# A change to a kernel

A Trainium2 kernel in raw Bass. Each change is traced through the code before it is run; then its result is given, and at the end why.

## The inputs

The reference program's inputs, by name, type and shape:

~~~text
x: float32 [8, 64, 512]
ctx_1024: float32 [8, 1601, 512]
itok_BxS_8_8191: int32 [8, 64]
itok_BxS2_1_8191: int32 [8, 1601]
mask_BxSxS2_if1: int32 [8, 64, 1601]
L0_xattn_W_q: float32 [512, 512]
L0_xattn_W_k: float32 [512, 512]
L0_xattn_W_v: float32 [512, 512]
L0_xattn_W_o: float32 [512, 512]
L0_attn_ln1_g: float32 [512]
L0_attn_ln1_b: float32 [512]
L0_attn_ln2_g: float32 [512]
L0_attn_ln2_b: float32 [512]
L0_attn_time_mix_k: float32 [512]
L0_attn_time_mix_v: float32 [512]
L0_attn_time_mix_r: float32 [512]
L0_attn_time_decay: float32 [512]
L0_attn_time_first: float32 [512]
L0_attn_Wk: float32 [512, 512]
L0_attn_Wv: float32 [512, 512]
L0_attn_Wr: float32 [512, 512]
L0_attn_Wo: float32 [512, 512]
L0_attn_cmix_k: float32 [512]
L0_attn_cmix_r: float32 [512]
L0_attn_Wck: float32 [2048, 512]
L0_attn_Wcv: float32 [512, 2048]
L0_attn_Wcr: float32 [512, 512]
L0_ffn_gate_W: float32 [512, 8]
L0_ffn_gate_b: float32 [8]
L0_ffn_W1: float32 [8, 512, 1024]
L0_ffn_b1: float32 [8, 1024]
L0_ffn_W2: float32 [8, 1024, 512]
L0_ffn_b2: float32 [8, 512]
L0_ffn_ln_gamma: float32 [512]
L0_ffn_ln_beta: float32 [512]
L1_xattn_Wq_c: float32 [512, 512]
L1_xattn_bq_c: float32 [512]
L1_xattn_Wk_s: float32 [512, 512]
L1_xattn_bk_s: float32 [512]
L1_xattn_Wv_s: float32 [512, 512]
L1_xattn_bv_s: float32 [512]
L1_xattn_Wq_s: float32 [512, 512]
L1_xattn_bq_s: float32 [512]
L1_xattn_Wk_c: float32 [512, 512]
L1_xattn_bk_c: float32 [512]
L1_xattn_Wv_c: float32 [512, 512]
L1_xattn_bv_c: float32 [512]
L1_xattn_Wg: float32 [512, 1024]
L1_xattn_bg: float32 [512]
L1_attn_W_in: float32 [512, 1024]
L1_attn_conv_w: float32 [1024, 1, 4]
L1_attn_conv_b: float32 [1024]
L1_attn_W_x: float32 [1024, 64]
L1_attn_W_dt: float32 [32, 1024]
L1_attn_b_dt: float32 [1024]
L1_attn_A_log: float32 [1024, 16]
L1_attn_D: float32 [1024]
L1_attn_W_out: float32 [1024, 512]
L1_ffn_router_w: float32 [8, 512]
L1_ffn_up_proj: float32 [8, 512, 1024]
L1_ffn_down_proj: float32 [8, 512, 512]
~~~

## The kernel

This version passes the check below. Parts that the changes do not touch are left out, as marked.

~~~python
from contextlib import ExitStack, contextmanager
import numpy as np
import concourse.bass as bass
from concourse import mybir
F32 = mybir.dt.float32
F16 = mybir.dt.float16
I32 = mybir.dt.int32
U32 = mybir.dt.uint32
ALU = mybir.AluOpType
ACT = mybir.ActivationFunctionType
AX_X = mybir.AxisListType.X
P = 128
B, S, D = 8, 64, 512
S2 = 1601
N = B * S
# ... lines 16 to 31 left out
for _name, _n in [("ln1_g", 4), ("ln1_b", 4), ("ln2_g", 4), ("ln2_b", 4), ("mix_k", 4), ("mix_v", 4), ("mix_r", 4),
                  ("decay", 4), ("first", 4), ("cmix_k", 4), ("cmix_r", 4), ("bq_c", 4), ("bk_s", 4), ("bv_s", 4),
                  ("bq_s", 4), ("bk_c", 4), ("bg", 4), ("conv_w", 32), ("conv_b", 8), ("b_dt", 8), ("A_log", 128),
# ... lines 35 to 52 left out
class Chain(Side):
    def __init__(self, eng, sem):
        super().__init__()
        self.eng, self.sem = eng, sem
    def done(self, ins):
        ins.then_inc(self.sem, 1)
        self.n += 1
    def wait(self):
        self.eng.wait_ge(self.sem, self.off + self.n)
    def link(self, ins):
        self.done(ins)
        self.wait()
class Ring:
# ... lines 66 to 79 left out
    def empty(self, ins):
        ins.then_inc(self.emptied, 1)
        self.takes.n += 1
def perceiver_kernel(nc, t, stages="ABCDEF"):
    with ExitStack() as ctx:
        def sb(name, shape, dt=F32):
            return ctx.enter_context(nc.sbuf_tensor(name, shape, dt))
        def sem(name):
            return ctx.enter_context(nc.semaphore(name))
        ps = ctx.enter_context(nc.psum_tensor("ps", [P, 8, 512], F32))
# ... lines 90 to 95 left out
        arena = sb("arena", [P, 27800])
        def col(name):
            a, n = COLS[name]
            return cols[:, a:a + n]
        def row(name, n=512):
            return rows[:, ROWS[name]:ROWS[name] + n]
        ident = col("ident")
# ... lines 103 to 116 left out
        def stat(n):
            v = small[:, sm[0]:sm[0] + n]
            sm[0] += n
            assert sm[0] <= 512
            return v
        def flat(v):
            return v.rearrange("p c n -> p (c n)")
# ... lines 124 to 144 left out
        a_wq = flat(a_S)[:, 0:C * D].rearrange("p (c n) -> p c n", c=C)
# ... lines 146 to 148 left out
        a_qpos = stat(1)
        a_mx, a_nm, a_rs, a_rd = stat(4), stat(8), stat(8), stat(8)
        SPLIT_AT = (1, 2, 3, 4)
        W_UP, P_UP = 64.0, 1024.0
# ... lines 153 to 160 left out
        b_w, b_omk = stat(4), stat(20)
# ... lines 162 to 170 left out
        c_h1, c_h2, c_e, c_rows = (ar.take(4 * P, 4) for _ in range(4))
# ... lines 172 to 193 left out
        c_sum, c_w, c_nmx = stat(4), stat(8), stat(4)
        c_tl, c_tend, c_tst, c_place = stat(8), stat(8), stat(8), stat(1)
        c_slot = stat(8).rearrange("p (k t) -> p k t", k=2)
# ... lines 197 to 200 left out
        d_Vc = ar.take(NT * D, NT)
        d_S = ar.take(S2)[0:S]
        d_PT = ar.take(KT_TILES * S, KT_TILES)
        d_qk_b = ar.take(C * S, C)
        d_sel = ar.take(C * P, C)
        d_P2 = ar.take(S)
        d_P2_all = ar.take(B * S, B)
        d_P2T = ar.take(NT * P, NT)
        d_bqk = ar.take(N)[0:1]
        d_ones = ar.take(P)[0:1]
        d_ctx = wbuf[:, 0, 0:KT_TILES * D].rearrange("p (c n) -> p c n", c=KT_TILES)
        d_pc = hn[0:S, 0:B * D].rearrange("p (b d) -> p b d", b=B)
        d_pcT, d_c2s, d_s2c, d_gate = d_qkT, d_qcT, d_kcT, d_g2T
        d_qbk, d_qb1, d_nm, d_rs, d_rd = stat(8), stat(1), stat(2), stat(2), stat(2)
        ar = Carve()
        e_xv, e_dx, e_de = (ar.take(8 * N, 8) for _ in range(3))
        G = 4
        e_dA, e_h, e_hC = (ar.take(2 * G * N, 2) for _ in range(3))
        e_wx = ar.take(512, 8)
        e_wdt = ar.take(DI)
        e_ssm = ar.take(N)
# ... lines 222 to 228 stand in the diff
        slot_in = [sem("slot0_in"), sem("slot1_in")]
        slot_free, kt_free, brows_free = sem("slot_free"), sem("kt_free"), sem("brows_free")
        ringV = Ring([0, 1, 2, 3], sem("vector_bank_filled"), sem("vector_bank_emptied"))
        ringS = Ring([4, 5, 6, 7], sem("scalar_bank_filled"), sem("scalar_bank_emptied"))
        dve_done, pool_done = sem("dve_done"), sem("pool_done")
        ln_var, ln_std, ln_rows = sem("ln_var"), sem("ln_std"), sem("ln_rows")
        ctx_in, ctxn_in = sem("ctx_in"), sem("ctxn_in")
        stage_in = [sem("stage0_in"), sem("stage1_in")]
        w_hi, w_split, ctx_hi, ctx_split, hi_made = (sem("w_hi"), sem("w_split"), sem("ctx_hi"), sem("ctx_split"),
                                                     sem("hi_made"))
        pos_in = sem("pos_in")
        bias_made = [sem("even_bias_made"), sem("odd_bias_made")]
        qbd_made = sem("qbd_made")
        row_max, probs_made = sem("row_max"), sem("probs_made")
        stage_w_in = sem("stage_w_in")
        mix_half, mix_made, eps_made = sem("mix_half"), sem("mix_made"), sem("eps_made")
        wkv_arg, wkv_exp, wkv_made, sq_made = sem("wkv_arg"), sem("wkv_exp"), sem("wkv_made"), sem("sq_made")
        gate_arg, gate_exp, oh_made = sem("gate_arg"), sem("gate_exp"), sem("oh_made")
        diag_made, split_made = sem("diag_made"), sem("split_made")
        gather_made, out_split, scattered = sem("gather_made"), sem("out_split"), sem("scattered")
        shifted = sem("shifted")
# ... lines 250 to 260 stand in the diff
                                                     sem("y_made"))
        waits_passed = sem("waits_passed")
        def held(eng):
            eng.sem_inc(waits_passed, 1)
        rows_summed = sem("rows_summed")
        y_taken, picked, inputs_made = sem("y_taken"), sem("picked"), sem("inputs_made")
        SLOTS = ([("A", 0, 4), ("B", 1, 4), ("B", 2, 4), ("B", 3, 4)] + [("C", 4 + e, 2) for e in range(2 * TILES_C)]
                 + [("D", 26, 4), ("D", 27, 4), ("E", 28, 2)] + [("F", 29 + e, 2) for e in range(TILES_F)])
        filled_at, so_far = {}, [0, 0]
        for st, n, transfers in SLOTS:
            if st in stages:
                so_far[n % 2] += 16 * transfers
            filled_at[n] = so_far[n % 2]
        ctx0, probs0 = (16, B * PAIRS) if "A" in stages else (0, 0)
        marks = {}
        w_in_E = 16 * (("B" in stages) + 2 * ("C" in stages) + 2)
        w_in_F = 16 * (("B" in stages) + 2 * ("C" in stages) + 2 * ("E" in stages) + 1)
        block = ctx.enter_context(nc.Block())
        @block.tensor
        def _(pe):
            fillsV, fillsS = ringV.fills, ringS.fills
            def group(ring, out, pairs, waits=None):
# ... lines 283 to 557 left out
            def stage_c():
                turn("C", h_tok)
                all_emptied(ringV)
                router(col("gate_W"))
# ... lines 562 to 580 left out
            def stage_f():
                turn("F", h_tok)
                all_emptied(ringV)
                router(col("router"))
# ... lines 585 to 595 left out
            def stage_d():
# ... lines 597 to 609 left out
                group(ringV, lambda k: ps[0:1, k, :], [(col("bq_s")[:, c:c + 1], d_kcT[:, c, :]) for c in range(C)])
                for b in range(B):
                    group(ringV, lambda k: ps[0:S, k, 0:1],
                          [(d_qcT[:, c, S * b:S * (b + 1)], col("bk_s")[:, c:c + 1]) for c in range(C)])
# ... lines 614 to 617 left out
                pe.wait_ge(d_vectors, 1)
# ... lines 619 to 660 left out
                for i in range(NT):
                    group(ringS, lambda k: ps[:, k, 0:S], [(flat(d_P2_all)[:, P * i:P * (i + 1)], col("interp"))])
# ... lines 663 to 681 left out
                def gated_rows(c):
                    pe.wait_ge(gated_made, c + 1)
                    bank = ringV.claim(pe)
                    for i in range(NT):
                        mm = nc.tensor.transpose(ps[:, bank, P * i:P * (i + 1)], d_gate[:, c, P * i:P * (i + 1)], ident)
                    ringV.fill(mm)
                for o in range(C):
                    group(ringS, lambda k: ps[:, k, :],
                          [(wg[:, c, P * o:P * (o + 1)], (d_c2s, d_s2c)[c // 4][:, c % 4, :]) for c in range(8)])
# ... lines 691 to 694 left out
            def stage_e():
# ... lines 696 to 702 left out
                group(ringS, lambda k: ps[0:S, k, :], [(e_wx[:, c, :], e_xv[:, c, :]) for c in range(8)],
                      lambda c: pe.wait_ge(xv_made, c + 1))
# ... lines 705 to 714 left out
                def project(c):
                    pe.wait_ge(y_taken, c + 1)
                    for i in range(NT):
                        mm = nc.tensor.matmul(ps[:, 4 + i, :], e_dx[:, c, P * i:P * (i + 1)], w_out[:, c, :],
# ... lines 719 to 743 left out
        def _(act):
            takes = ringS.takes
            norms = [0]
            def norm():
                norms[0] += 1
                act.wait_ge(ln_var, norms[0])
                nc.scalar.activation(ln_sd, ln_mv[:, :, 1], ACT.Sqrt, bias=ln_eps).then_inc(ln_std, 1)
            def from_bank(out, part, func, **kw):
                bank = ringS.take(act)
                ringS.empty(nc.scalar.activation(out, part(bank), func, **kw))
            def whole(k):
# ... lines 755 to 757 left out
            def stage_a():
                norm()
                act.wait_ge(slot_in[0], 48)
                for k, dst in enumerate((a_wk, a_wv)):
                    if k:
                        act.wait_ge(w_split, 1)
                    nc.scalar.activation(flat(dst[0]), wbuf[:, 0, 2048 * (k + 1):2048 * (k + 2)], ACT.Copy,
                                         scale=W_UP).then_inc(w_hi, 1)
                seenV = Side()
                seenV.n = marks["turn A"]
                def upper(ring, takes, out, part, scale):
                    act.wait_ge(ring.filled, takes.off + (takes.n + 1))
                    bank = ring.banks[takes.n % len(ring.banks)]
                    nc.scalar.activation(out, part(bank), ACT.Copy, scale=scale).then_inc(hi_made, 1)
# ... lines 772 to 778 left out
                for o in range(C):
                    from_bank(a_QT[:, o, :], whole, ACT.Copy, scale=float(HD) ** -0.5)
# ... lines 781 to 791 left out
                def exps(b, p):
                    act.wait_ge(row_max, b * PAIRS + (p + 1))
                    nc.scalar.activation(a_S[:, p % 2, :], a_S[:, p % 2, :], ACT.Exp, bias=a_nm[:, p:p + 1],
                                         accum_out=a_rs[:, p:p + 1]).then_inc(probs_made, 1)
                def odd_bias(b, p):
# ... lines 797 to 799 left out
                    nc.scalar.activation(a_bias[:, 1, :], a_dist, ACT.Copy, scale=col("slopes")[:, p:p + 1]) \
# ... lines 801 to 850 left out
                for c in range(C):
                    from_bank(a_attnT[:, c, :], whole, ACT.Copy)
            def stage_b():
                nc.scalar.activation(b_w, col("decay"), ACT.Exp).then_inc(wkv_exp, 1)
                norm()
                norm()
                def halves(mixes, mark):
                    act.wait_ge(ringV.emptied, marks[mark])
                    for name, dst in mixes:
                        for c in range(C):
                            nc.scalar.activation(dst[:, c, :], b_xxT[:, c, :], ACT.Copy, scale=col(name)[:, c:c + 1]) \
# ... lines 862 to 865 left out
                def project(name):
                    dst, func, scale = {"k": (b_k, ACT.Copy, 1.0), "v": (b_v, ACT.Copy, 1.0), "r": (b_r, ACT.Exp, -1.0)}[name[0]]
                    from_bank(dst[:, int(name[1]), :].rearrange("p (s t) -> p t s", t=B), by_time, func, scale=scale)
                def exps(c):
                    act.wait_ge(wkv_arg, c + 1)
                    v = flat(b_wkv[c][:, 0:4])
                    nc.scalar.activation(v, v, ACT.Exp).then_inc(wkv_exp, 1)
# ... lines 873 to 880 left out
                for f in range(16):
                    from_bank(b_kk[:, f, :], whole, ACT.Relu)
                for i in range(NT):
                    from_bank(b_rr[:, i, :], whole, ACT.Exp, scale=-1.0)
            gates = [0]
            def gate_exps():
                gates[0] += 1
                act.wait_ge(gate_arg, gates[0])
                for i in range(NT):
                    nc.scalar.activation(c_e8[:, i, :], c_m8[:, i, :], ACT.Exp, bias=c_nmx[:, i:i + 1],
                                         accum_out=c_sum[:, i:i + 1]).then_inc(gate_exp, 1)
            relus = Side()
            def tiles(n_tiles, hidden, first_slot, scale, weighed=False, ahead=None):
                def gathered():
                    from_bank(c_xg, lambda k: ps[:, k, :].rearrange("p (c n) -> p c n", c=C), ACT.Copy)
                def step(j, k, slot_count, last=False):
# ... lines 897 to 902 left out
                    nc.scalar.activation(c_ohi, ps[:, bank, :], ACT.Copy, **scale)
                    ringS.empty(nc.scalar.activation(flat(c_rows), ps[:, bank, :], ACT.Copy, **scale))
# ... lines 905 to 918 left out
            def stage_c():
                norm()
                gate_exps()
                def hidden(k, slot_count):
                    act.wait_ge(slot_in[k % 2], slot_count)
                    for m in range(2):
                        nc.scalar.activation(flat(c_w2[0])[:, 2048 * m:2048 * (m + 1)],
                                             wbuf[:, k % 2, 4096 + 2048 * m:4096 + 2048 * (m + 1)], ACT.Copy,
                                             scale=W_UP).then_inc(w2_hi, 1)
                    for half_of in range(2):
                        bank = ringS.take(act)
                        for f in range(4):
                            o = 4 * half_of + f
                            ins = nc.scalar.activation(c_hid[:, o, :], ps[:, bank, P * f:P * (f + 1)], ACT.Relu,
                                                       bias=wbuf[:, k % 2, 8192 + o:8193 + o])
                            if f < 3:
                                ins.then_inc(relu_made, 1)
                        ringS.empty(ins)
# ... lines 937 to 941 left out
                def routed():
                    from_bank(c_ohT[0:EXPERTS], lambda k: ps[0:EXPERTS, k, :], ACT.Copy)
                    from_bank(flat(c_rk), lambda k: ps[:, k, 0:(NT + 1) * EXPERTS], ACT.Copy)
                for k in range(2):
                    tiles(TILES_C, hidden, 4 + TILES_C * k, {"scale": 1 / W_UP},
                          ahead=(routed, lambda: from_bank(c_bc[:, 1, :], whole, ACT.Copy)) if k == 0 else None)
                norm()
            def stage_d():
                norm()
                for dst, bias in ((d_qcT, "bq_c"), (d_kcT, "bk_c")):
                    for c in range(C):
                        from_bank(dst[:, c, :], whole, ACT.Identity, bias=col(bias)[:, c:c + 1])
                for dst in (d_qkT, d_g2T):
                    for c in range(C):
                        from_bank(dst[:, c, :], whole, ACT.Copy)
                def exps(b):
                    act.wait_ge(row_max, b + (probs0 + 1))
                    nc.scalar.activation(d_S, d_S, ACT.Exp, bias=d_nm[0:S, 0:1],
                                         accum_out=d_rs[0:S, 0:1]).then_inc(probs_made, 1)
                    act.wait_ge(s2_arg, b + 1)
                    nc.scalar.activation(d_P2, d_P2, ACT.Exp, bias=d_nm[:, 1:2],
                                         accum_out=d_rs[:, 1:2]).then_inc(s2_exp, 1)
                def turn_probs():
                    for g in (0, 2):
                        from_bank(d_PT[:, 3 * g:3 * g + 3, :],
                                  lambda k: ps[:, k, 0:3 * S].rearrange("p (j n) -> p j n", j=3), ACT.Copy)
                    from_bank(d_PT[0:LAST, KT_TILES - 1, :], lambda k: ps[0:LAST, k, 0:S], ACT.Copy)
                exps(0)
                with act.Fori(1, B, 1) as b:
                    with takes.loop(b, 1, B - 1, 3):
                        turn_probs()
                        exps(b)
                turn_probs()
                act.wait_ge(d_vectors, 1)
                for i in range(NT):
                    bank = ringS.take(act)
                    nc.scalar.activation(d_P2T[0:S, i, 0:S], ps[0:S, bank, 0:S], ACT.Copy)
                    ringS.empty(nc.scalar.activation(d_P2T[S:P, i, S:P], ps[S:P, bank, 0:S], ACT.Copy))
                for dst in (d_s2c, d_pcT):
                    for c in range(C):
# ... lines 982 to 996 stand in the diff
                    nc.scalar.activation(e_dx[:, c, :], ps[:, ringV.banks[(marks["conv"] + c) % 4], :], ACT.Identity,
# ... lines 998 to 1005 stand in the diff
                    nc.scalar.activation(e_dx[:, c, :], flat(e_dA)[:, N * c:N * (c + 1)], ACT.Exp).then_inc(dt_exp, 1)
                for c in range(8):
                    from_bank(e_de[:, c, :], whole, ACT.Identity, bias=col("b_dt")[:, c:c + 1])
                    if c:
                        small_exp(c - 1)
                small_exp(7)
                for c in range(8):
                    act.wait_ge(dt_exp, c + 1)
                    nc.scalar.activation(flat(e_h)[:, N * c:N * (c + 1)], e_dx[:, c, :], ACT.Ln, bias=1.0).then_inc(dt_ln, 1)
                act.wait_ge(neg_a, 2)
                def decays(c, g):
                    k = c * (NS // G) + g
                    if k >= 2:
                        act.wait_ge(h_made, k - 1)
                    else:
                        act.wait_ge(dt_exp, 8)
                    if g == 0:
                        act.wait_ge(delta_made, c + 1)
                    for n in range(G):
                        a = NS * c + G * g + n
                        ins = nc.scalar.activation(e_dA[:, g % 2, N * n:N * (n + 1)], e_de[:, c, :], ACT.Exp,
                                                   scale=e_negA[:, a:a + 1])
                    ins.then_inc(da_made, 1)
                for g in range(NS // G):
                    for n in range(G * g, G * (g + 1)):
                        from_bank(e_B[:, N * n:N * (n + 1)], whole, ACT.Copy)
                    for n in range(G * g, G * (g + 1)):
                        from_bank(e_C[n // 8][:, N * (n % 8):N * (n % 8 + 1)], whole, ACT.Copy)
                    if g < 2:
                        decays(0, g)
                for c in range(8):
                    for g in range(NS // G):
                        if c or g >= 2:
                            decays(c, g)
            def stage_f():
                norm()
                gate_exps()
# ... lines 1043 to 1049 stand in the diff
                if st in stages:
                    run()
        @block.gpsimd
        def _(pool):
            chain = Chain(pool, pool_done)
            pool.wait_ge(in_consts, 32)
            def stage_a():
                def distances(b):
                    pool.wait_ge(pos_in, b * 64 + 64)
                    held(pool)
                    nc.gpsimd.tensor_scalar(a_dist, a_dist.bitcast(I32), a_qpos.bitcast(I32), None, ALU.subtract)
                    chain.link(nc.gpsimd.tensor_scalar(a_mask, a_mask.bitcast(I32), 0.0, -1e30, ALU.is_equal, ALU.mult))
                    chain.link(nc.gpsimd.tensor_tensor(a_dist, a_dist, a_mask, ALU.add))
                def even_bias(b, p, first=False):
                    if not first:
                        pool.wait_ge(row_max, b * PAIRS + (p - 1))
                        held(pool)
                    nc.gpsimd.tensor_scalar(a_bias[:, 0, :], a_dist, col("slopes")[:, p:p + 1], None,
                                            ALU.mult).then_inc(bias_made[0], 1)
                def ctx_lower(b, c):
                    pool.wait_ge(ctx_hi, b * 4 + (c + 1))
                    held(pool)
                    nc.gpsimd.tensor_tensor(a_ctx[1][:, c, :], a_stage[c % 2], a_ctx[0][:, c, :],
                                            ALU.subtract).then_inc(ctx_split, 1)
                distances(0)
                even_bias(0, 0, first=True)
                even_bias(0, 2)
                with pool.Fori(1, B, 1) as b:
                    with chain.loop(b, 1, B - 1, 2):
                        even_bias(b - 1, 4)
                        ctx_lower(b, 0)
                        ctx_lower(b, 1)
                        even_bias(b - 1, 6)
                        ctx_lower(b, 2)
                        ctx_lower(b, 3)
                        distances(b)
                        even_bias(b, 0)
                        even_bias(b, 2)
                even_bias(B - 1, 4)
# ... lines 1089 to 1102 stand in the diff
                    held(pool)
                    rows_of = d_ctxT[:, :, 0:S * STRIDE].rearrange("p c (i r) -> p c i r", r=STRIDE)
                    for k in range(2):
                        ins = nc.gpsimd.tensor_copy(d_sel[:, :, S * k:S * (k + 1)], rows_of[:, :, :, PICK + k])
                    ins.then_inc(picked, 1)
                pick(0)
                with pool.Fori(1, B, 1) as b:
                    pool.wait_ge(s2_arg, b)
                    pick(b)
            def stage_c():
                pool.wait_ge(ln_rows, NT * (NORMS.index("C") + 1))
                for i in range(NT):
                    nc.gpsimd.tensor_tensor(x[:, i, :], x[:, i, :], row("beta"), ALU.add).then_inc(shifted, 1)
            if "A" in stages:
                stage_a()
            if "C" in stages:
                stage_c()
            if "D" in stages:
                stage_d()
            if "E" in stages:
                stage_e()
        @block.vector
        def _(dve):
            V = nc.vector
            chain = Chain(dve, dve_done)
            link = chain.link
# ... lines 1129 to 1133 left out
            def add_bank(dst, i):
                bank = ringV.take(dve)
                ringV.empty(V.tensor_tensor(dst[:, i, :], dst[:, i, :], ps[:, bank, :], ALU.add))
                own()
                chain.done(V.bn_stats(ln_st[:, 6 * i:6 * i + 6], dst[:, i, :]))
            def moments(src, begun=False):
                if not begun:
                    for i in range(NT):
                        chain.done(V.bn_stats(ln_st[:, 6 * i:6 * i + 6], src[:, i, :]))
                chain.wait()
                for i in range(NT):
                    ins = V.bn_aggr(ln_mv[:, i, :], ln_st[:, 6 * i:6 * i + 6])
# ... lines 1146 to 1148 left out
                link(V.reciprocal(ln_rstd, ln_sd))
            def norm(src, dst, begun=False):
                moments(src, begun)
                for i in range(NT):
                    V.tensor_scalar(dst[:, i, :], src[:, i, :], ln_mv[:, i, 0:1], ln_rstd[:, i:i + 1],
                                    ALU.subtract, ALU.mult).then_inc(ln_rows, 1)
            def own_rows():
                dve.wait_ge(ln_rows, NT * norms[0])
            def turned(dst, gain=None):
                for i in range(NT):
# ... lines 1159 to 1161 left out
                    else:
                        for c in range(C):
                            ins = V.tensor_scalar(dst[:, c, P * i:P * (i + 1)], ps[:, bank, P * c:P * (c + 1)],
                                                  col(gain + "_g")[:, c:c + 1], col(gain + "_b")[:, c:c + 1],
                                                  ALU.mult, ALU.add)
                    ringV.empty(ins)
            link(V.memset(ln_eps, 1e-5))
# ... lines 1169 to 1172 left out
            def stage_a():
                norm(x, h_tok)
                turned(hT)
                for k, dst in enumerate((a_wk, a_wv)):
                    dve.wait_ge(w_hi, k + 1)
                    V.scalar_tensor_tensor(out=flat(dst[1]), in0=wbuf[:, 0, 2048 * (k + 1):2048 * (k + 2)], scalar=W_UP,
                                           in1=flat(dst[0]), op0=ALU.mult, op1=ALU.subtract).then_inc(w_split, 1)
                seenS, uppers = Side(), Side()
                seenS.n = marks["q"]
                def lower(ring, side, hi, lo, part, scale):
                    dve.wait_ge(hi_made, uppers.off + (uppers.n + 1))
                    bank = ring.banks[side.n % len(ring.banks)]
                    V.scalar_tensor_tensor(out=lo, in0=part(bank), scalar=scale, in1=hi, op0=ALU.mult,
                                           op1=ALU.subtract).then_inc(ring.emptied, 1)
# ... lines 1187 to 1200 left out
                def add_bias(b, p, j, first):
# ... lines 1202 to 1208 left out
                    ringV.empty(V.tensor_tensor_reduce(a_S[:, p % 2, lo:hi], ps[:, bank, 0:hi - lo],
# ... lines 1210 to 1214 left out
                def heads_out(b, p):
                    rd = a_rd[:, p:p + 1]
                    link(V.tensor_scalar(rd, a_rs[:, p:p + 1], 1.0, P_UP, ALU.add, ALU.mult))
                    link(V.reciprocal(rd, rd))
# ... lines 1219 to 1221 left out
                    for h, rows_of in enumerate((slice(0, S), slice(S, P))):
                        ins = V.scalar_tensor_tensor(out=a_attn[:, b, at + HD * h:at + HD * (h + 1)],
                                                     in0=ps[rows_of, bank, HD * h:HD * (h + 1)], scalar=rd[rows_of],
                                                     in1=a_low[rows_of, HD * h:HD * (h + 1)], op0=ALU.mult, op1=ALU.add)
                    ringV.empty(ins)
                def head(b, first):
# ... lines 1228 to 1236 left out
                    for dst, src in blocks:
                        V.tensor_tensor(dst[1], src, dst[0], ALU.subtract).then_inc(qbd_made, 1)
# ... lines 1239 to 1265 left out
                for c in range(C):
                    dve.wait_ge(ctx_hi, c + 1)
                    V.tensor_tensor(a_ctx[1][:, c, :], a_ctx0[:, c, :], a_ctx[0][:, c, :], ALU.subtract).then_inc(ctx_split, 1)
                dve.wait_ge(ringS.emptied, marks["q"])
                head(0, True)
                with dve.Fori(1, B, 1) as b:
                    with takes.loop(b, 1, B - 1, 60), chain.loop(b, 1, B - 1, 24), seenS.loop(b, 1, B - 1, 44), \
# ... lines 1273 to 1282 left out
                chain.wait()
            def stage_b():
# ... lines 1285 to 1303 left out
                first = col("first")
# ... lines 1305 to 1308 left out
                def exponents(c):
# ... lines 1310 to 1316 left out
                    chain.done(V.memset(by_time(PP)[:, :, 0:1], -BIG))
                    link(V.tensor_tensor_scan(PN, DEN, k, -BIG, ALU.add, ALU.max))
                    link(V.tensor_copy(by_time(PP)[:, :, 1:], by_time(PN)[:, :, 0:B - 1]))
                    chain.done(V.scalar_tensor_tensor(out=NUM, in0=k, scalar=u, in1=PP, op0=ALU.add, op1=ALU.max))
                    V.scalar_tensor_tensor(out=E1p, in0=PP, scalar=w, in1=PN, op0=ALU.add, op1=ALU.subtract)
                    V.tensor_tensor(E2p, k, PN, ALU.subtract)
                    chain.wait()
                    V.tensor_tensor(E1, PP, NUM, ALU.subtract)
                    V.scalar_tensor_tensor(out=E2, in0=k, scalar=u, in1=NUM, op0=ALU.add,
                                           op1=ALU.subtract).then_inc(wkv_arg, 1)
                def sums(c):
# ... lines 1328 to 1331 left out
                    chain.done(V.tensor_tensor(PP, E2p, v, ALU.mult))
                    link(V.tensor_tensor_scan(DEN, E1p, E2p, 0.0, ALU.mult, ALU.add))
                    link(V.tensor_tensor_scan(PN, E1p, PP, 0.0, ALU.mult, ALU.add))
                    chain.done(V.tensor_tensor(NUM, E2, v, ALU.mult))
                    chain.done(V.tensor_tensor(by_time(E1p)[:, :, 1:], by_time(E1)[:, :, 1:], by_time(PN)[:, :, 0:B - 1], ALU.mult))
                    link(V.tensor_tensor(by_time(E2p)[:, :, 1:], by_time(E1)[:, :, 1:], by_time(DEN)[:, :, 0:B - 1], ALU.mult))
                    projected("r%d" % c)
                    chain.done(V.tensor_scalar(rr, rr, 1.0, None, ALU.add))
                    link(V.tensor_tensor(by_time(E2)[:, :, 1:], by_time(E2)[:, :, 1:], by_time(E2p)[:, :, 1:], ALU.add))
                    chain.done(V.tensor_tensor(by_time(NUM)[:, :, 1:], by_time(NUM)[:, :, 1:], by_time(E1p)[:, :, 1:], ALU.add))
                    link(V.tensor_tensor(E2, E2, rr, ALU.mult))
                    link(V.reciprocal(E2, E2))
# ... lines 1344 to 1358 left out
                link(V.tensor_scalar(flat(rr), flat(rr), 1.0, None, ALU.add))
                link(V.reciprocal(flat(rr), flat(rr)))
                for i in range(NT):
                    chain.done(V.tensor_tensor(x[:, i, :], x[:, i, :], b_h1[:, i, :], ALU.add))
                    bank = ringV.take(dve)
                    ringV.empty(V.tensor_tensor(rr[:, i, :], rr[:, i, :], ps[:, bank, :], ALU.mult))
                    own()
                    chain.wait()
                    link(V.tensor_tensor(x[:, i, :], x[:, i, :], rr[:, i, :], ALU.add))
                    chain.done(V.bn_stats(ln_st[:, 6 * i:6 * i + 6], x[:, i, :]))
            gates = [0]
            def route(bias):
                for i in range(NT):
                    bank = ringV.take(dve)
                    if bias:
                        ins = V.tensor_tensor(c_lg[:, i, :], ps[:, bank, 0:EXPERTS], row("gate_b", EXPERTS), ALU.add)
                    else:
                        ins = V.tensor_copy(c_lg[:, i, :], ps[:, bank, 0:EXPERTS])
                    ringV.empty(ins)
                own()
                for i in range(NT):
                    link(V.max(c_m8[:, i, :], c_lg[:, i, :]))
                    chain.done(V.max_index(c_ix[:, i, :].bitcast(U32), c_m8[:, i, :], c_lg[:, i, :]))
                chain.wait()
                V.tensor_scalar(c_nmx, c_m8[:, :, 0], -1.0, None, ALU.mult).then_inc(gate_arg, 1)
                link(V.tensor_copy(c_ixf, c_ix.bitcast(U32)))
                for k in range(2):
                    for i in range(NT):
                        ins = V.tensor_scalar(c_oh[:, k, i, :], col("iota"), c_ixf[:, i, k:k + 1], None, ALU.is_equal)
# ... lines 1388 to 1391 left out
            def places(n_tiles, oh, which, expert_row, here=True):
                if here:
                    bank = ringV.take(dve)
                    ringV.empty(V.tensor_copy(flat(c_rk), ps[:, bank, 0:(NT + 1) * EXPERTS]))
# ... lines 1396 to 1401 left out
                chain.done(V.memset(c_tst, 1.0))
                chain.wait()
                link(V.tensor_tensor_scan(c_tend, c_tst, c_tl, 0.0, ALU.mult, ALU.add))
                link(V.tensor_tensor(c_tst, c_tend, c_tl, ALU.subtract))
# ... lines 1406 to 1416 left out
                for k in which:
# ... lines 1418 to 1422 left out
                    if here:
                        bank = ringV.take(dve)
                        ringV.empty(V.tensor_copy(c_bc[:, k, :], ps[:, bank, :]))
            def split(src):
                link(V.tensor_copy(c_hi, src))
                V.tensor_tensor(c_lo, src, c_hi, ALU.subtract).then_inc(split_made, 1)
            def tiles(n_tiles, which, hidden, g0, weigh=None, ahead=None):
                t0 = tiles_done[0]
                def gather_matrix():
                    for i in range(NT):
                        ins = V.tensor_scalar(c_sel[:, i, :], c_iota, c_slot[:, which[0], i:i + 1], None, ALU.is_equal)
                    if len(which) == 2:
                        link(ins)
                        for i in range(NT):
                            ins = V.scalar_tensor_tensor(out=c_sel[:, i, :], in0=c_iota, scalar=c_slot[:, which[1], i:i + 1],
                                                         in1=c_sel[:, i, :], op0=ALU.is_equal, op1=ALU.add)
                    ins.then_inc(gather_made, 1)
                def step(j, parity, first=False, last=False, late=0):
# ... lines 1441 to 1457 left out
                    V.tensor_tensor(c_olo, flat(c_rows), c_ohi, ALU.subtract).then_inc(out_split, 1)
                link(V.tensor_copy(c_place, c_p))
                gather_matrix()
                per = chain.n
                step(0, 0, first=True)
                per = chain.n - per
                loops = (n_tiles - 3) // 2
                with dve.Fori(0, loops, 1) as it:
                    with chain.loop(it, 0, loops, 2 * per):
# ... lines 1467 to 1477 left out
            def stage_c():
# ... lines 1479 to 1481 left out
                link(V.reciprocal(c_sum, c_sum))
                for k in range(2):
                    chain.done(V.tensor_tensor(c_w[:, 4 * k:4 * k + 4], c_e8[:, :, k], c_sum, ALU.mult))
                chain.wait()
# ... lines 1486 to 1488 left out
                ringV.empty(V.tensor_copy(c_ohT[0:EXPERTS], ps[0:EXPERTS, bank, :]))
                places(TILES_C, lambda m: c_oh[:, m], (0,), 0)
                split(h_tok)
                def lower_halves(j, parity):
                    t0 = tiles_done[0]
                    w = wbuf[:, (4 + t0 + parity) % 2, 4096:8192]
                    for m in range(2):
# ... lines 1496 to 1498 left out
                        V.scalar_tensor_tensor(out=flat(c_w2[1])[:, cut], in0=w[:, cut], scalar=W_UP,
                                               in1=flat(c_w2[0])[:, cut], op0=ALU.mult,
                                               op1=ALU.subtract).then_inc(w2_split, 1)
                    for m in range(2):
# ... lines 1503 to 1505 left out
                        V.tensor_tensor(c_hid16[1][:, cut], c_hid[:, cut], c_hid16[0][:, cut],
                                        ALU.subtract).then_inc(hid_split, 1)
                for k in range(2):
# ... lines 1509 to 1511 left out
                    for i in range(NT):
# ... lines 1513 to 1517 left out
                        ringV.empty(V.scalar_tensor_tensor(out=c_res[:, i, :], in0=ps[:, bank, :], scalar=weight,
# ... lines 1519 to 1523 left out
                for i in range(NT):
                    V.scalar_tensor_tensor(out=c_acc[:, i, :], in0=c_res[:, i, :], scalar=ln_mv[:, i, 0:1],
                                           in1=row("gamma"), op0=ALU.subtract, op1=ALU.mult).then_inc(ln_rows, 1)
                own_rows()
                dve.wait_ge(shifted, NT)
                for i in range(NT):
                    ins = V.scalar_tensor_tensor(out=x[:, i, :], in0=c_acc[:, i, :], scalar=ln_rstd[:, i:i + 1],
                                                 in1=x[:, i, :], op0=ALU.mult, op1=ALU.add)
                link(ins)
            def stage_f():
                norm(x, h_tok, begun="E" in stages)
                turned(hT)
                route(False)
                link(V.tensor_tensor(c_sum, c_e8[:, :, 0], c_e8[:, :, 1], ALU.add))
                link(V.reciprocal(c_sum, c_sum))
                for k in range(2):
                    chain.done(V.tensor_tensor(c_w[:, 4 * k:4 * k + 4], c_e8[:, :, k], c_sum, ALU.mult))
                chain.wait()
                dve.wait_ge(stage_w_in, w_in_F)
                V.tensor_tensor(c_ohc, c_oh[:, 0], c_oh[:, 1], ALU.add).then_inc(oh_made, 1)
                places(TILES_F, lambda m: c_oh[:, m], (0, 1), 0)
                weights_of = flat(c_acc).rearrange("p (k n) -> p k n", k=4)[:, 0:2]
                picked = flat(c_res).rearrange("p (k n) -> p k n", k=4)[:, 0:2]
                for k in range(2):
                    for i in range(NT):
                        ins = V.tensor_scalar(c_diag[:, i, :], ident, c_w[:, 4 * k + i:4 * k + i + 1], None, ALU.mult)
                    ins.then_inc(diag_made, 1)
                    bank = ringV.take(dve)
                    ringV.empty(V.tensor_copy(weights_of[:, k, :], ps[:, bank, :]))
# ... lines 1553 to 1560 stand in the diff
                    V.tensor_tensor(c_hid[:, 0:4, :], c_e, c_h2, ALU.mult).then_inc(hid_made, 1)
                def weigh(j):
                    for k in range(2):
                        ins = V.scalar_tensor_tensor(out=picked[:, k, :], in0=c_bc[:, k, :], scalar=c_place,
                                                     in1=weights_of[:, k, :], op0=ALU.is_equal, op1=ALU.mult)
                    link(ins)
                    V.tensor_reduce(c_wcol[:, 0:1], flat(picked), AX_X, ALU.add).then_inc(wcol_made, 1)
                tiles(TILES_F, (0, 1), hidden, marks["tiles"][-1], weigh)
                for i in range(NT):
                    bank = ringV.take(dve)
                    ringV.empty(V.tensor_copy(x[:, i, :], ps[:, bank, :]))
# ... lines 1572 to 1578 stand in the diff
                turned(hT)
                bank = ringV.take(dve)
                ringV.empty(V.tensor_copy(d_bqk, ps[0:1, bank, :]))
                for b in range(B):
                    bank = ringV.take(dve)
                    ringV.empty(V.tensor_copy(d_qbk[0:S, b:b + 1], ps[0:S, bank, 0:1]))
                for i in range(NT):
                    bank = ringV.take(dve)
                    ringV.empty(V.tensor_tensor(d_Vc[:, i, :], ps[:, bank, :], row("bv_c"), ALU.add))
                own()
                dve.wait_ge(ringS.emptied, marks["qk"])
                def latents(b):
                    V.tensor_copy(d_qk_b, d_qkT[:, :, bass.ds(b * S, S)]).then_inc(qkb_made, 1)
                    link(V.tensor_copy(d_qb1[0:S], d_qbk[0:S, bass.ds(b, 1)]))
                def scores(b):
                    for lo, hi in CHUNKS:
                        bank = ringV.take(dve)
                        ringV.empty(V.tensor_scalar(d_S[:, lo:hi], ps[0:S, bank, 0:hi - lo], d_qb1[0:S], scale,
                                                    ALU.add, ALU.mult))
                    own()
                    V.tensor_reduce(d_nm[0:S, 0:1], d_S, AX_X, ALU.max, negate=True).then_inc(row_max, 1)
                    if not isinstance(b, int):
# ... lines 1601 to 1603 left out
                    ringV.empty(V.tensor_scalar(d_P2, ps[:, bank, 0:S], scale, None, ALU.mult))
# ... lines 1605 to 1607 left out
                    link(V.reciprocal(d_rd[:, 1:2], d_rs[:, 1:2]))
                    V.tensor_scalar(d_P2_all[:, b, :], d_P2, d_rd[:, 1:2], None, ALU.mult).then_inc(s2_made, 1)
                def turn_probs():
                    for g in (1, 3):
                        bank = ringV.take(dve)
                        ringV.empty(V.tensor_copy(d_PT[:, 3 * g:3 * g + 3, :],
                                                  ps[:, bank, 0:3 * S].rearrange("p (j n) -> p j n", j=3)))
                def weighted_ctx(b):
                    bank = ringV.take(dve)
                    ringV.empty(V.tensor_scalar(d_pc[:, b, :], ps[0:S, bank, :], d_rd[0:S, 0:1], None, ALU.mult))
                latents(0)
                scores(0)
                link(V.reciprocal(d_rd[0:S, 0:1], d_rs[0:S, 0:1]))
                with dve.Fori(1, B, 1) as b:
                    with takes.loop(b, 1, B - 1, 8), chain.loop(b, 1, B - 1, 3):
                        latents(b)
                        turn_probs()
                        scores(b)
                        weighted_ctx(b - 1)
                        own()
                        link(V.reciprocal(d_rd[0:S, 0:1], d_rs[0:S, 0:1]))
                turn_probs()
                weighted_ctx(B - 1)
                def add_rows(c):
                    bank = ringV.take(dve)
                    part = x[:, :, P * c:P * (c + 1)]
                    ringV.empty(V.tensor_tensor(part, part, ps[:, bank, :].rearrange("p (t n) -> p t n", t=NT), ALU.add))
                dve.wait_ge(ringS.emptied, marks["gate"])
# ... lines 1636 to 1645 stand in the diff
                        add_rows(c - 1)
                add_rows(C - 1)
                own()
            def stage_e():
                norm(x, h_tok)
                turned(hT)
# ... lines 1652 to 1660 stand in the diff
                    cv = e_dx[:, c, :].rearrange("p (b s) -> p b s", b=B)
                    dve.wait_ge(conv_tap, c + 1)
                    for d in (1, 2, 3):
                        w = cw[:, TAPS * (c + 1) - 1 - d:TAPS * (c + 1) - d]
                        ins = V.scalar_tensor_tensor(out=cv[:, :, d:], in0=v[:, :, 0:S - d], scalar=w, in1=cv[:, :, d:],
                                                     op0=ALU.mult, op1=ALU.add)
# ... lines 1667 to 1675 stand in the diff
                    z = e_de[:, c, :]
                    V.scalar_tensor_tensor(out=flat(e_dA)[:, N * c:N * (c + 1)], in0=z, scalar=-1.0, in1=z, op0=ALU.mult,
                                           op1=ALU.min).then_inc(dt_arg, 1)
                def softplus(c):
                    z, u = e_de[:, c, :], e_dx[:, c, :]
                    ln, q = (flat(v)[:, N * c:N * (c + 1)] for v in (e_h, e_hC))
                    dve.wait_ge(dt_exp, c + 1)
                    link(V.tensor_scalar(q, u, -0.25, 1 / 3, ALU.mult, ALU.add))
                    link(V.tensor_tensor(q, q, u, ALU.mult))
                    link(V.scalar_tensor_tensor(out=q, in0=q, scalar=-0.5, in1=u, op0=ALU.add, op1=ALU.mult))
                    link(V.scalar_tensor_tensor(out=q, in0=q, scalar=1.0, in1=u, op0=ALU.add, op1=ALU.mult))
                    chain.done(V.scalar_tensor_tensor(out=q, in0=u, scalar=1 / 64, in1=q, op0=ALU.is_lt, op1=ALU.mult))
                    dve.wait_ge(dt_ln, c + 1)
                    link(V.scalar_tensor_tensor(out=ln, in0=u, scalar=1 / 64, in1=ln, op0=ALU.is_ge, op1=ALU.mult))
                    link(V.tensor_tensor(ln, ln, q, ALU.add))
                    link(V.scalar_tensor_tensor(out=z, in0=z, scalar=0.0, in1=ln, op0=ALU.max, op1=ALU.add))
                    link(V.tensor_tensor(u, z, e_xv[:, c, :], ALU.mult))
                    V.memset(z.rearrange("p (b s) -> p b s", s=S)[:, :, 0:1], 1e28).then_inc(delta_made, 1)
                for c in range(8):
                    softplus(c)
                def y_rows(c):
                    dve.wait_ge(y_made, (NS // G) * (c + 1))
                    V.scalar_tensor_tensor(out=e_dx[:, c, :], in0=e_xv[:, c, :], scalar=col("D")[:, c:c + 1],
# ... lines 1699 to 1708 left out
                for c in range(8):
                    for g in range(NS // G):
# ... lines 1711 to 1717 left out
                        dx = e_dx[:, c:c + 1, :].broadcast_to([P, G, N])
# ... lines 1719 to 1731 left out
                for i in range(NT):
                    dve.wait_ge(rows_summed, i + 1)
                    link(V.tensor_tensor(x[:, i, :], x[:, i, :], ps[:, 4 + i, :], ALU.add))
                    chain.done(V.bn_stats(ln_st[:, 6 * i:6 * i + 6], x[:, i, :]))
                chain.wait()
# ... lines 1737 to 1741 left out
        def _(sp):
# ... lines 1743 to 1769 left out
            if "A" in stages:
                def load_part(dst, k):
                    sp.dma_start(dst, t["wA"][:, 2048 * k:2048 * (k + 1)]).then_inc(slot_in[0], 16)
                load_part(flat(a_wq), 0)
# ... lines 1774 to 1793 left out
                load_part(flat(a_wo), 3)
# ... lines 1795 to 1863 left out
def layout(i):
# ... lines 1865 to 1872 left out
    packed = {
# ... lines 1874 to 1878 left out
        "bq_s": vec(f[L1x + "bq_s"]), "bk_c": vec(f[L1x + "bk_c"]), "bg": vec(f[L1x + "bg"]),
# ... lines 1880 to 1927 left out
~~~

## The check

Each version is built for the chip and then run in the instruction-level simulator with its race detector on. The run must end, and the outputs must be finite and agree with the reference within bounds. A version can fail by a data race, a semaphore race, a deadlock, NaN or inf, wrong values, a read of memory that it has not written, or a refusal by the build. The simulator fills memory that was never written with NaN and refuses most reads of bytes that still belong to an earlier tile.

## Change 1, to the kernel above

~~~diff
--- before.py
+++ after.py
@@ -222,7 +222,7 @@
         e_B = wbuf[:, 1, 0:NS * N]
         e_C = [hn[:, 0:8 * N], wbuf[:, 0, 0:8 * N]]
         e_negA = stat(128)
-        ln_eps, ln_sd, ln_rstd, ln_st, d_nbg = stat(1), stat(4), stat(4), stat(24), stat(4)
+        ln_eps, ln_sd, ln_rstd, ln_st = stat(1), stat(4), stat(4), stat(24)
         ln_mv = stat(8).rearrange("p (t k) -> p t k", k=2)
         NORMS = [n for n in ("A", "B0", "B1", "B2", "C", "C2", "D", "E", "F") if n[0] in stages]
         in_consts, in_x = sem("in_consts"), sem("in_x")
@@ -250,11 +250,10 @@
         relu_made = sem("relu_made")
         w2_hi, w2_split, hid_hi, hid_split = sem("w2_hi"), sem("w2_split"), sem("hid_hi"), sem("hid_split")
         tiles_known, wcol_made, hid_made = sem("tiles_known"), sem("wcol_made"), sem("hid_made")
-        gated_made, nbg_made, d_vectors = sem("gated_made"), sem("nbg_made"), sem("d_vectors")
+        gated_made, d_vectors = sem("gated_made"), sem("d_vectors")
         qkb_made, s2_arg, s2_exp, s2_made = sem("qkb_made"), sem("s2_arg"), sem("s2_exp"), sem("s2_made")
         x_made, out_done = sem("x_made"), sem("out_done")
-        conv_exp, xv_made = sem("conv_exp"), sem("xv_made")
-        conv_tap, conv_sum, conv_inv = sem("conv_tap"), sem("conv_sum"), sem("conv_inv")
+        conv_gate, xv_made, conv_tap = sem("conv_gate"), sem("xv_made"), sem("conv_tap")
         dt_arg, dt_exp, dt_ln = sem("dt_arg"), sem("dt_exp"), sem("dt_ln")
         delta_made = sem("delta_made")
         neg_a, da_made, h_made, hc_made, y_made = (sem("neg_a"), sem("da_made"), sem("h_made"), sem("hc_made"),
@@ -982,15 +981,14 @@
                         from_bank(dst[:, c, :], whole, ACT.Copy)
                 for c in range(C):
                     from_bank(d_c2s[:, c, :], whole, ACT.Identity, bias=col("bv_s")[:, c:c + 1])
-                act.wait_ge(nbg_made, 1)
                 for c in range(C):
-                    from_bank(d_gate[:, c, :], whole, ACT.Exp, scale=-1.0, bias=d_nbg[:, c:c + 1])
+                    from_bank(d_gate[:, c, :], whole, ACT.Sigmoid, bias=col("bg")[:, c:c + 1])
             def stage_e():
                 nc.scalar.activation(e_negA, col("A_log"), ACT.Exp).then_inc(neg_a, 1)
                 norm()
-                def silu_exp(c):
+                def silu_gate(c):
                     act.wait_ge(ringV.emptied, marks["conv"] + c + 1)
-                    nc.scalar.activation(e_de[:, c, :], e_dx[:, c, :], ACT.Exp, scale=-1.0).then_inc(conv_exp, 1)
+                    nc.scalar.activation(e_de[:, c, :], e_dx[:, c, :], ACT.Sigmoid).then_inc(conv_gate, 1)
                 cw, cb = col("conv_w"), col("conv_b")
                 for c in range(8):
                     act.wait_ge(ringV.filled, marks["conv"] + c + 1)
@@ -998,8 +996,8 @@
                                          scale=cw[:, TAPS * (c + 1) - 1:TAPS * (c + 1)],
                                          bias=cb[:, c:c + 1]).then_inc(conv_tap, 1)
                     if c:
-                        silu_exp(c - 1)
-                silu_exp(7)
+                        silu_gate(c - 1)
+                silu_gate(7)
                 from_bank(e_ssm[0:S], lambda k: ps[0:S, k, :], ACT.Copy)
                 def small_exp(c):
                     act.wait_ge(dt_arg, c + 1)
@@ -1043,7 +1041,7 @@
                 def hidden(k, slot_count):
                     bank = ringS.take(act)
                     nc.scalar.activation(flat(c_h1), ps[:, bank, :], ACT.Copy)
-                    ringS.empty(nc.scalar.activation(flat(c_e), ps[:, bank, :], ACT.Exp, scale=-1.0))
+                    ringS.empty(nc.scalar.activation(flat(c_e), ps[:, bank, :], ACT.Sigmoid))
                     from_bank(flat(c_h2), whole, ACT.Copy)
                 tiles(TILES_F, hidden, 29, {"scale": c_wcol[:, 0:1]}, weighed=True)
             for st, run in (("A", stage_a), ("B", stage_b), ("C", stage_c), ("D", stage_d), ("E", stage_e), ("F", stage_f)):
@@ -1089,14 +1087,8 @@
                 even_bias(B - 1, 6)
             def stage_e():
                 for c in range(8):
-                    pool.wait_ge(conv_exp, c + 1)
-                    nc.gpsimd.tensor_scalar(e_de[:, c, :], e_de[:, c, :], 1.0, None, ALU.add).then_inc(conv_sum, 1)
-                    if c:
-                        pool.wait_ge(conv_inv, c)
-                        nc.gpsimd.tensor_tensor(e_xv[:, c - 1, :], e_dx[:, c - 1, :], e_de[:, c - 1, :],
-                                                ALU.mult).then_inc(xv_made, 1)
-                pool.wait_ge(conv_inv, 8)
-                nc.gpsimd.tensor_tensor(e_xv[:, 7, :], e_dx[:, 7, :], e_de[:, 7, :], ALU.mult).then_inc(xv_made, 1)
+                    pool.wait_ge(conv_gate, c + 1)
+                    nc.gpsimd.tensor_tensor(e_xv[:, c, :], e_dx[:, c, :], e_de[:, c, :], ALU.mult).then_inc(xv_made, 1)
             def stage_d():
                 def pick(b):
                     pool.wait_ge(ctx_in, b * 32 + (ctx0 + 32))
@@ -1553,8 +1545,6 @@
                 split(h_tok)
                 def hidden(j, parity):
                     dve.wait_ge(ringS.emptied, j * 4 + (marks["tiles"][-1] + 2))
-                    link(V.tensor_scalar(flat(c_e), flat(c_e), 1.0, None, ALU.add))
-                    link(V.reciprocal(flat(c_e), flat(c_e)))
                     link(V.tensor_tensor(flat(c_e), flat(c_e), flat(c_h1), ALU.mult))
                     dve.wait_ge(ringS.emptied, j * 4 + (marks["tiles"][-1] + 3))
                     held(dve)
@@ -1572,7 +1562,6 @@
                 own()
             def stage_d():
                 scale = float(D) ** -0.5
-                V.tensor_scalar(d_nbg, col("bg"), -1.0, None, ALU.mult).then_inc(nbg_made, 1)
                 norm(x, h_tok)
                 link(V.memset(d_P2T, 0.0))
                 V.memset(d_ones, 1.0).then_inc(d_vectors, 1)
@@ -1636,10 +1625,8 @@
                 diff = flat(d_ctxT)[:, 0:N]
                 for c in range(C):
                     g = d_gate[:, c, :]
-                    chain.done(V.tensor_tensor(diff, d_c2s[:, c, :], d_s2c[:, c, :], ALU.subtract))
+                    link(V.tensor_tensor(diff, d_c2s[:, c, :], d_s2c[:, c, :], ALU.subtract))
                     dve.wait_ge(ringS.emptied, marks["gate"] + c + 1)
-                    link(V.tensor_scalar(g, g, 1.0, None, ALU.add))
-                    link(V.reciprocal(g, g))
                     link(V.tensor_tensor(g, g, diff, ALU.mult))
                     V.tensor_tensor(g, g, d_s2c[:, c, :], ALU.add).then_inc(gated_made, 1)
                     if c:
@@ -1652,9 +1639,6 @@
                 dve.wait_ge(neg_a, 1)
                 V.tensor_scalar(e_negA, e_negA, -1.0, None, ALU.mult).then_inc(neg_a, 1)
                 cw = col("conv_w")
-                def inverse(c):
-                    dve.wait_ge(conv_sum, c + 1)
-                    V.reciprocal(e_de[:, c, :], e_de[:, c, :]).then_inc(conv_inv, 1)
                 for c in range(8):
                     bank = ringV.take(dve)
                     v = ps[:, bank, :].rearrange("p (b s) -> p b s", b=B)
@@ -1667,9 +1651,6 @@
                         if d < 3:
                             link(ins)
                     ringV.empty(ins)
-                    if c:
-                        inverse(c - 1)
-                inverse(7)
                 dve.wait_ge(xv_made, 8)
                 for c in range(8):
                     dve.wait_ge(ringS.emptied, marks["dt"] - 8 + c + 1)
~~~

### Trace

1. The hunks in order.
 - Allocation: `d_nbg`, 4 columns of `small`, goes; `ln_mv` moves down by 4.
 - Semaphores: `nbg_made`, `conv_exp`, `conv_sum`, `conv_inv` go; `conv_gate` comes.
 - ACT stage D: the `nbg_made` wait goes; `d_gate` is written by Sigmoid with bias `col("bg")`.
 - ACT stage E: `silu_gate(c)` writes `e_de[:, c]` by Sigmoid and increments `conv_gate`.
 - ACT stage F: `c_e` becomes Sigmoid of the bank.
 - Pool stage E: one wait and one product per c, into `e_xv`.
 - DVE stage F: add and reciprocal on `c_e` go.
 - DVE stage D: the `d_nbg` write goes; in the gate loop add and reciprocal go, and the `diff` write becomes a `link`.
 - DVE stage E: `inverse` and its calls go.

2. Arithmetic. Stage D formerly formed exp(-z - bg), added 1 and inverted: 1/(1+exp(-(z+bg))). Sigmoid of z + bg is the same number, and ACTIVATE computes `func(scale * in + bias)`, by the Trainium skill's "ScalarE: Activation LUTs". Scale now defaults to 1 and the bias sign is positive. At z + bg = 0 both give 0.5. In E, x = `e_dx[:, c]` times Sigmoid(x) replaces x/(1+exp(-x)). In F, `c_e` is Sigmoid of the same bank that `c_h1` copies, and `c_e*c_h1*c_h2` follows. No leftover add or reciprocal stands on any of the three. That skill page gives sigmoid a budget of 40 ULP against 400 for exp, so the values do not loosen noticeably. For a very negative input, the old exp could grow large; Sigmoid remains within 0 to 1.

3. Operands. `col("bg")[:, c:c + 1]` is a [128, 1] slice; `bg` is in the four-column list and packed by `layout` as `vec(f[L1x + "bg"])`. The same stage already uses `col("bv_s")` as an ACT bias. Sigmoid reads PSUM or SBUF and writes fp32 SBUF. The Pool product has three SBUF operands `e_xv`, `e_dx`, `e_de`; none is in PSUM. Legal.

4. Does removing `nbg_made` drop some other ordering? Its increment was the first DVE instruction of stage D, before `norm(x, h_tok)`. ACT reaches the gate evictions only after its other stage D waits and bank takes, so it protected only `d_nbg`. `d_gate` aliases `d_g2T`; its ACT overwrite follows `ringS.take` of the gate banks, whose PE matmuls follow PE's earlier work. The removed wait never ordered those readers. Closed by the bank take.

5. DVE gate loop. For c=0: `link(... diff ...)` completes; `dve.wait_ge(ringS.emptied, marks["gate"] + c + 1)` waits for marks+1, which is `d_gate[:, 0]` written. Then `g*diff` is linked, then `g + d_s2c` increments `gated_made` to 1. Is `diff` visible to the multiply? Previously later links covered the `chain.done`; now its own `link` waits at once, so the same-engine read-after-write has its semaphore. c=1: `diff` is overwritten after the linked multiply of c=0 has finished reading. c=3: waits marks+4 and makes `gated_made` 4. PE waits c+1 each time. Two increments fewer per trip apply to `chain.n` at build time, and this Python loop holds no fixed chain total.

6. Fixed loop constants. Stage D's `chain.loop(b, 1, B - 1, 3)` covers `latents` (1 link), the s2 reciprocal (1), and the `d_rd` reciprocal (1): 3, none touched. In F, `per = chain.n - per` measures `step(0, ...)`, then `chain.loop(..., 2 * per)`. `hidden` now contributes one link instead of three, in every step alike, so `per` falls by 2 with it. The body of `step` is left out, but the measured form carries the change.

7. F, `hidden`. Each tile empties ringS four times: gathered, h1/e, h2, output. DVE waits j*4 + marks + 2; that increment is attached to the `c_e` Sigmoid, the next ACT instruction after the `c_h1` copy. Could `c_h1` still be in flight? ScalarE is strict FIFO by the Trainium skill's tensor engine page, and the increment comes from the later activation of that queue, but FIFO alone speaks of order in the queue. In the old code, two linked `c_e` operations stood between this wait and the first read of `c_h1`, yet neither carried an ACT signal, so the synchronisation edge available to `c_h1` was exactly this same increment. The edge is unchanged; real time shortens by two DVE operations, while the ACT copy precedes a whole 512-column activation. This leaves a small doubt, not a broken edge. Then +3 covers `c_h2`, and `link` covers `c_e` for the last product. `c_h1` on the next tile follows a new bank claim after `hid_made`, as printed by the PE/ACT dependency through that tile; the exact PE line is left out and its signal still follows both multiplies.

8. Pool in E, producers. ACT issues tap c (`conv_tap`), then Sigmoid for c-1. `silu_gate(0)` waits emptied marks+1, attached to the d=3 tap on DVE, after links for d=1 and d=2. So `e_dx[:, 0]` is complete. It writes `e_de[:, 0]` and makes `conv_gate` 1. Pool waits 1, reads both: DVE's write reaches Pool transitively through ACT's wait. Middle c=4: ACT waits marks+5, gate becomes 5, Pool waits 5. Last: `silu_gate(7)` gives 8 and Pool ends `xv_made` at 8. A single ACT source increments `conv_gate`; no wait can be met by another engine.

9. Pool in E, overwriters. Does ACT's `from_bank(e_de[:, c, :], ... Identity ...)` overtake Pool's read of `e_de`? Before it, ACT evicts the `e_ssm` bank, filled by the PE group whose waits are `pe.wait_ge(xv_made, c + 1)` up to 8. Thus all eight Pool products are complete. The same line orders `small_exp` writes of `e_dx` after Pool's reads. DVE waits `xv_made` 8 before its dt work. All removed `conv_inv` orderings are replaced.

10. Does the earlier write of `e_xv[:, 0]` collide with stage D arena readers? Pool now starts after gate 1 instead of the inverse behind conv bank 1. `conv_gate` still implies conv bank 0 filled by PE and emptied by DVE, after stage D and E's norm. Pool's own `pick` reads need more than their place in its queue: PE waits on `picked` before later bank fills, and that reaches Pool through DVE, ACT and `conv_gate`. Exact PE turn lines are left out; no printed line contradicts this. Deadlock: DVE no longer waits on Pool inside the conv loop, so ACT, DVE and Pool form a forward chain.

11. Forecast. The riskiest new access is Pool's direct read of `e_de` against ACT's dt eviction, closed by the PE waits on `xv_made` and the `e_ssm` bank. Chain counts follow at build time, values are identical algebraically, and no fault was found. A pass is expected; the residue is the simulator's treatment of Sigmoid and the left-out turn lines.

Verdict before the run: it passes the check (chance of passing: 90 in 100).

### Result

The version passed the check. It also gave the right result on a Trainium2 chip.

## Why change 1 passed

A near version failed with a data race:

~~~text
RaceCondition: Single-core race (core 0)
READ(arena) without proper synchronization with prior op WRITE(arena) which is DVE instruction #2248, but this READ is only synchronized with DVE instructions through #2247.
Prior Instruction I-9255 : DVE TensorTensor wait:S[scalar_bank_emptied]>=539 out=[dt.float32@arena_set:[[27800, 128], [1, 512]]] in=[dt.float32@arena_set+10500:[[27800, 128], [1, 512]], dt.float32@arena_set+12548:[[27800, 128], [1, 512]]] op=AluOpType.subtract  update:S[dve_done]++1
[cut]
~~~

From that version to this one:

~~~diff
--- before.py
+++ after.py
@@ -1626,5 +1626,5 @@
                 for c in range(C):
                     g = d_gate[:, c, :]
-                    chain.done(V.tensor_tensor(diff, d_c2s[:, c, :], d_s2c[:, c, :], ALU.subtract))
+                    link(V.tensor_tensor(diff, d_c2s[:, c, :], d_s2c[:, c, :], ALU.subtract))
                     dve.wait_ge(ringS.emptied, marks["gate"] + c + 1)
                     link(V.tensor_tensor(g, g, diff, ALU.mult))
~~~

The change removes two links that silently did a second job. In the old gate loop the subtract into `diff` was only `chain.done(...)`. The add and reciprocal on `g` followed as `link(...)`, and `link` waits for the whole of `self.off + self.n`, so it covered the subtract before `link(V.tensor_tensor(g, g, diff, ALU.mult))` read it. With both gone, the remaining `dve.wait_ge(ringS.emptied, marks["gate"] + c + 1)` proves only that ACT wrote `d_gate`. The product's own link waits after its read. The new `link(V.tensor_tensor(diff, ...))` supplies the missing wait.

The near version keeps `chain.done` there. Its message names a DVE subtract with `update:S[dve_done]++1`, DVE instruction #2248, and a read synchronized only through #2247. The reader is cut off and is likely the first product. The subtract carries `scalar_bank_emptied>=539`, which fits the wait on `marks["gate"]` just before the loop, so likely c = 0.

The rule comes from the message and from the Trainium skill's "VectorE: DVE Perf Modes": queue order and the DRAIN do not make a same-engine read after write safe. The Pool side holds because the `e_ssm` matmuls wait for `xv_made` up to 8 before ACT rewrites `e_de`.

The trace in hindsight. The forecast was right, and step 5 decided it: it saw that the later links had covered `chain.done`, and that the subtract's "own `link` waits at once". The near version's message confirms that reading. Recounted: two increments fewer per gate trip, `per` lower by 2 in stage F, `conv_gate` and `xv_made` both ending at 8. Step 9's closure of `e_de` and `e_dx` stands on printed lines.

Step 7 on the next tile's `c_h1`, and step 10 on the stage turn, rested on left-out lines. Step 6 also rested on left-out lines of `scores` and `step`. The result settles, for this run, the doubts over `c_h1`, Sigmoid in the simulator and the early `e_xv` writes; the chip run also gave the right result.

To carry over. When linked Vector operations between a `chain.done` producer and its reader are deleted, check that a wait that covers the producer, or an explicit drain, still precedes the read; a wait on another engine's semaphore there does not replace it where that engine's increment follows no wait covering the producer.
